# Exponent pipeline depth: five `leaky`/`wts` slots, a shorter mask ring, and a named ScalarE lookahead

A Trainium2 kernel in raw Bass, reviewed for correctness before it was run.

## The reference

~~~python
import numpy as np
import jax
import jax.numpy as jnp
def _softmax(x, axis=-1):
    return jax.nn.softmax(x, axis=axis)
def _gelu(x):
    return jax.nn.gelu(x, approximate=True)
def _silu(x):
    return jax.nn.silu(x)
def _sigmoid(x):
    return jax.nn.sigmoid(x)
def _layernorm(x, axis=-1, eps=1e-05):
    m = jnp.mean(x, axis=axis, keepdims=True)
    v = jnp.var(x, axis=axis, keepdims=True)
    return (x - m) / jnp.sqrt(v + eps)
def _scatter_add(tgt, idx, src, axis=0):
    return tgt.at[idx].add(src)
def _segment_sum(src, seg, n):
    return jax.ops.segment_sum(src, seg, n)
kernel_name = 'mk_adj_resnorm_d1_adj_r2_fb9445'
def setup_inputs(seed: int=0):
    np.random.seed(seed)
    _w = jnp.asarray
    def _rec_inputs():
        import jax
        import jax.numpy as jnp
        _gk = jax.random.key(seed)
        x = -9.806e-05 + 1 * jax.random.normal(jax.random.fold_in(_gk, 1), (4096, 64), jnp.float32)
        _w = (1.0 + jnp.arange(4096, dtype=jnp.float32)) ** (-0.5)
        _w = _w / _w.mean()
        _pij = jnp.clip(0.000488281 * _w[:, None] * _w[None, :], 0.0, 1.0)
        _a = jax.random.uniform(jax.random.fold_in(_gk, 2), (4096, 4096)) < _pij
        adj = _a.astype(jnp.int32)
        return (x, adj)
    x, adj = _rec_inputs()
    def _L0_gnn_setup():
        import jax, jax.numpy as jnp
        import numpy as np
        ALPHA = 0.2
        NEG_BIG = -9000000000000000.0
        key = jax.random.key(seed)
        k1, k2, k3, k4, k5 = jax.random.split(key, 5)
        N, M, F_in, F_out = (4096, 4096, 64, 64)
        item_embs = jax.random.normal(k1, (N, F_in), dtype=jnp.float32)
        entity_embs = jax.random.normal(k2, (M, F_in), dtype=jnp.float32)
        adj = jax.random.randint(k3, (N, M), 0, 2, dtype=jnp.int32)
        W = jax.random.normal(k4, (F_in, F_out), dtype=jnp.float32)
        a = jax.random.normal(k5, (2 * F_out, 1), dtype=jnp.float32)
        return {'item_embs': item_embs, 'entity_embs': entity_embs, 'adj': adj, 'W': W, 'a': a}
    _L0_gnn_all = _L0_gnn_setup()
    _L0_gnn_in = {k: v for k, v in _L0_gnn_all.items() if k in ('entity_embs', 'W', 'a')}
    del _L0_gnn_all
    return {'x': x, 'adj': adj, 'L0_gnn_entity_embs': _L0_gnn_in['entity_embs'], 'L0_gnn_W': _L0_gnn_in['W'], 'L0_gnn_a': _L0_gnn_in['a']}
def reference(x, adj, L0_gnn_entity_embs, L0_gnn_W, L0_gnn_a):
    import jax
    import jax.numpy as jnp
    def _L0_gnn_ref(item_embs, entity_embs, adj, W, a):
        import jax, jax.numpy as jnp
        import numpy as np
        ALPHA = 0.2
        NEG_BIG = -9000000000000000.0
        F_out = W.shape[1]
        Wh = item_embs @ W
        We = entity_embs @ W
        a1 = a[:F_out, 0]
        a2 = a[F_out:, 0]
        scores = (Wh @ a1)[:, None] + (We @ a2)[None, :]
        e = jnp.where(scores > 0, scores, ALPHA * scores)
        e = jnp.where(adj > 0, e, NEG_BIG)
        attention = jax.nn.softmax(e, axis=1)
        entity_emb_weighted = attention @ entity_embs
        h_prime = entity_emb_weighted + item_embs
        return jax.nn.elu(h_prime)
    x = _layernorm(x + _L0_gnn_ref(x, L0_gnn_entity_embs, adj, L0_gnn_W, L0_gnn_a), axis=-1)
    return x
_drawn_inputs = setup_inputs
def setup_inputs(seed=0):
    import zlib
    import numpy as np
    out = dict(_drawn_inputs(seed))
    spreads = {}
    factors = {}
    for name, (base, spread) in spreads.items():
        noise = np.random.default_rng([zlib.crc32(name.encode()), seed]).standard_normal(out[name].shape)
        drawn = base * np.exp(spread * noise) if base else spread * noise
        out[name] = jnp.asarray(drawn.astype(out[name].dtype))
    for name, factor in factors.items():
        out[name] = (out[name] * factor).astype(out[name].dtype)
    return out
~~~

## The kernel before

This version passed the check below.

~~~python
import numpy as np
import concourse.bass as bass
from concourse import mybir
from contextlib import ExitStack
P = 128
N, M, F = 4096, 4096, 64
SIZES = (4, 8, 8, 7, 5)
T = max(SIZES)
NG = len(SIZES)
TILE0 = [sum(SIZES[:g]) for g in range(NG)]
NT = N // P
NB = M // P
H = M // 2
HB = NB // 2
HALVES = [(g, f, t) for g in range(NG) for f in range(2) for t in range(SIZES[g])]
RING = 28
AHEAD = 4
SLOTS = 4
PARTS = 6
SUM_BLOCKS = 7
ACT_FIRST, ACT_LAST = 5, 3
LAG = 4
FA = F + 1
ALPHA = 0.2
BIG = 8192.0
EPS = 1e-5
def attention_layernorm(nc, x, adj, ent_blocks, turned_in, weights_in, out):
    fp32, bf16, i32 = mybir.dt.float32, mybir.dt.bfloat16, mybir.dt.int32
    ALU, ACT, AX = mybir.AluOpType, mybir.ActivationFunctionType, mybir.AxisListType
    def rows(a, g):
        part = a[P * TILE0[g]:P * (TILE0[g] + SIZES[g]), :]
        return part.rearrange("(p t) m -> p t m", p=P)
    ctx = ExitStack()
    with ctx:
        def sb(name, shape, dt):
            return ctx.enter_context(nc.sbuf_tensor(name, shape, dt))
        def sem(name):
            return ctx.enter_context(nc.semaphore(name))
        mask = sb("mask", [P, RING, H], bf16)
        qn = sb("qn", [P, M], bf16)
        found = sb("found", [P, H], bf16)
        pb = sb("pb", [P, N], fp32)
        ent_sb = sb("ent_sb", [P, NB, FA], fp32)
        x_sb = sb("x_sb", [P, T, F], fp32)
        leaky = sb("leaky", [P, SLOTS, P * T], fp32)
        wts = sb("wts", [P, SLOTS, P * T], fp32)
        diag = sb("diag", [P, 2, T, P], bf16)
        ident = sb("ident", [P, P], bf16)
        w_sb = sb("w_sb", [F, 2 * F + 2], fp32)
        a_rep = sb("a_rep", [F, 2, P], fp32)
        wa_rep = sb("wa_rep", [P, 2, P], fp32)
        wa2_row = sb("wa2_row", [P, F], fp32)
        onesf = sb("onesf", [P, P], fp32)
        identf = sb("identf", [P, P], fp32)
        acc_sb = sb("acc_sb", [FA, P * T], fp32)
        qcol = sb("qcol", [P, NB], fp32)
        q_hi = sb("q_hi", [P, NB], fp32)
        q_lo = sb("q_lo", [P, NB], fp32)
        pcol = sb("pcol", [P, NT], fp32)
        qm = sb("qm", [P, 2], fp32)
        qg = sb("qg", [P, 2], fp32)
        margin = sb("margin", [P, 1], fp32)
        qabs = sb("qabs", [P, 1], fp32)
        qrange = sb("qrange", [P, 1], fp32)
        qmin_neg = sb("qmin_neg", [P, 1], fp32)
        qmin = sb("qmin", [P, 1], fp32)
        qinv = sb("qinv", [P, 1], fp32)
        qoff = sb("qoff", [P, 1], fp32)
        top = sb("top", [P, 2, NT], fp32)
        empty = sb("empty", [P, NT], fp32)
        st = sb("st", [P, 4, T], fp32)
        ent_sum = sb("ent_sum", [P, FA], fp32)
        h = sb("h", [P, T, FA], fp32)
        e = sb("e", [P, T, F], fp32)
        y = sb("y", [P, T, F], fp32)
        total = sb("total", [P, T], fp32)
        minus1 = sb("minus1", [P, T], fp32)
        mean = sb("mean", [P, T], fp32)
        var = sb("var", [P, T], fp32)
        rstd = sb("rstd", [P, T], fp32)
        mhalf = sb("mhalf", [P, T], fp32)
        y_out = sb("y_out", [P, T, F], fp32)
        ent_wa2 = wts[:, 0:2, :].rearrange("p s (b f) -> p (s b) f", f=F)
        turned = mask[:, RING - 4:RING, :].rearrange("p t m -> p (t m)").bitcast(fp32)
        X = [ctx.enter_context(nc.psum_tensor(f"X{i}", [P, P * T], fp32)) for i in range(3)]
        acc = [ctx.enter_context(nc.psum_tensor(f"acc{i}", [P, 512], fp32)) for i in range(2)]
        bank = [X[i][:, 512 * k:512 * k + 512] for i in range(3) for k in range(2)] + [a[:, :] for a in acc]
        w_in = sem("w_in")
        cols_in = [sem(f"cols_in{k}") for k in range(2)]
        ent_in = sem("ent_in")
        adj_in = [sem(f"adj_in{i}") for i in range(AHEAD)]
        x_in = sem("x_in")
        out_done = sem("out_done")
        ident_done = sem("ident_done")
        const_done = sem("const_done")
        wa_zero = sem("wa_zero")
        wa_mm = sem("wa_mm")
        wa_done = sem("wa_done")
        rep_done = sem("rep_done")
        qcol_step = sem("qcol_step")
        qmax_done = sem("qmax_done")
        q_all = sem("q_all")
        q_step = sem("q_step")
        q_parts = sem("q_parts")
        scale_done = sem("scale_done")
        q_mm = sem("q_mm")
        p_mm = sem("p_mm")
        q_lo_rows = sem("q_lo_rows")
        q_hi_rows = sem("q_hi_rows")
        p_rows = sem("p_rows")
        pcol_mm = sem("pcol_mm")
        pcol_done = sem("pcol_done")
        sum_mm = sem("sum_mm")
        sum_done = sem("sum_done")
        top_done = sem("top_done")
        mask_done = sem("mask_done")
        act_mask_done = sem("act_mask_done")
        st_step = sem("st_step")
        diag_done = sem("diag_done")
        x_done = sem("x_done")
        leaky_done = sem("leaky_done")
        leaky_last_done = sem("leaky_last_done")
        z_done = sem("z_done")
        w_done = sem("w_done")
        w_used = sem("w_used")
        acc_free = sem("acc_free")
        sums_done = sem("sums_done")
        sums_free = sem("sums_free")
        ep_step = sem("ep_step")
        att_done = sem("att_done")
        elu_step = sem("elu_step")
        elu_done = sem("elu_done")
        y_done = sem("y_done")
        last_step = sem("last_step")
        last_att_done = sem("last_att_done")
        last_elu_done = sem("last_elu_done")
        last_var_done = sem("last_var_done")
        last_rstd_done = sem("last_rstd_done")
        last_done = sem("last_done")
        block = ctx.enter_context(nc.Block())
        SUMS = LAG + 3
        passes = []
        for g in range(NG):
            passes += [(g, b) for b in range(SUMS)] + [(g - 1, None)] * (g > 0) + [(g, b) for b in range(SUMS, NB)]
        passes.append((NG - 1, None))
        place = {at: n for n, at in enumerate(passes)}
        def slot(g, b):
            return X[place[g, b] % len(X)]
        def searched(g, b):
            return 0 if g + 1 == NG else -(-(b + 1) * 2 * SIZES[g + 1] // NB)
        qneg = top[:, 0, 0:NB]
        def sums_at(t):
            return slice(512 * (t // 4) + FA * (t % 4), 512 * (t // 4) + FA * (t % 4) + FA)
        def cols(g):
            return P * SIZES[g]
        def acc_parts(g):
            return [(a, min(512, cols(g) - 512 * a)) for a in range(-(-cols(g) // 512))]
        def by_act(n):
            g = HALVES[n][0]
            return n >= ACT_FIRST if g == 0 else n % 2 == 1 if g == 1 else n % 4 == 3 if g <= ACT_LAST else False
        def masks_of(act_ones, n):
            return sum(by_act(m) == act_ones for m in range(n + 1))
        def mask_made(engine, n):
            engine.wait_ge(act_mask_done if by_act(n) else mask_done, masks_of(by_act(n), n))
        def blocks_before(n):
            g, f, _ = HALVES[n]
            return NB * g + HB * (f + 1)
        def halves_before(g):
            return 2 * TILE0[g]
        @block.sync
        def _(sp):
            sp.dma_start(w_sb[:, :], weights_in).then_inc(w_in, 16)
            sp.dma_start(ent_sb[:, :, 0:F], ent_blocks).then_inc(ent_in, 16)
            for k in range(2):
                sp.dma_start(turned[:, H * k:H * k + H], turned_in[:, H * k:H * k + H]).then_inc(cols_in[k], 16)
            sp.dma_start(x_sb[:, 0:SIZES[0], :], rows(x, 0)).then_inc(x_in, 16)
            for g in range(NG):
                if g < NG - 1:
                    sp.wait_ge(y_done, g + 1)
                else:
                    sp.wait_ge(last_done, 1)
                sp.dma_start(rows(out, g), y_out[:, 0:SIZES[g], :]).then_inc(out_done, 16)
                if g + 1 < NG:
                    sp.dma_start(x_sb[:, 0:SIZES[g + 1], :], rows(x, g + 1)).then_inc(x_in, 16)
            sp.wait_ge(out_done, 16 * NG)
        @block.gpsimd
        def _(pool):
            pool.memset(ident[:, :], 0.0).then_inc(ident_done, 1)
            pool.memset(identf[:, :], 0.0).then_inc(ident_done, 1)
            pool.memset(minus1[:, :], -1.0).then_inc(ident_done, 1)
            pool.wait_ge(ident_done, 3)
            pool.affine_select(out=identf[:, :], in_=identf[:, :], compare_op=ALU.not_equal, fill=1.0,
                               base=0, pattern=[[-1, P]], channel_multiplier=1).then_inc(ident_done, 1)
            pool.affine_select(out=ident[:, :], in_=ident[:, :], compare_op=ALU.not_equal, fill=1.0,
                               base=0, pattern=[[-1, P]], channel_multiplier=1).then_inc(ident_done, 1)
            def load(n):
                g, f, t = HALVES[n]
                if n == RING - 4:
                    pool.wait_ge(pcol_mm, 2)
                if n >= RING and (n == RING or blocks_before(n - RING) != blocks_before(n - RING - 1)):
                    pool.wait_ge(x_done, blocks_before(n - RING))
                if n >= AHEAD:
                    mask_made(pool, n - AHEAD)
                pool.dma_start(mask[:, n % RING, :], rows(adj, g)[:, t, H * f:H * f + H]).then_inc(adj_in[n % AHEAD], 16)
            chained = [0]
            def chain(ins):
                chained[0] += 1
                ins.then_inc(ep_step, 1)
                pool.wait_ge(ep_step, chained[0])
            def add_up(total, src, n):
                width = F // 2
                while width:
                    to = e[:, 0:n, 0:width] if width > 1 else total[:, 0:n].unsqueeze(2)
                    chain(pool.tensor_tensor(to, src[:, 0:n, 0:width], src[:, 0:n, width:2 * width], ALU.add))
                    src, width = e, width // 2
            def finish(g, part):
                n = SIZES[g]
                y_g, e_g, x_gr = y[:, 0:n, :], e[:, 0:n, :], x_sb[:, 0:n, :]
                small = lambda a: a[:, 0:n]
                spread = lambda a: a[:, 0:n].unsqueeze(2).to_broadcast([P, n, F])
                if part == 0:
                    h_g, none = h[:, 0:n, 0:F], empty[:, TILE0[g]:TILE0[g] + n]
                    pool.wait_ge(diag_done, g + 1)
                    pool.wait_ge(sum_done, 1)
                    chain(pool.tensor_tensor(e_g, ent_sum[:, 0:F].unsqueeze(1).to_broadcast([P, n, F]),
                                             none.unsqueeze(2).to_broadcast([P, n, F]), ALU.mult))
                    chain(pool.tensor_scalar(small(total), none, float(M), 0.0, ALU.mult, ALU.add))
                    pool.wait_ge(sums_free, g + 1)
                    chain(pool.tensor_tensor(small(total).unsqueeze(2), small(total).unsqueeze(2), h[:, 0:n, F:FA], ALU.add))
                    chain(pool.tensor_tensor(h_g, h_g, e_g, ALU.add))
                    pool.wait_ge(x_in, 16 * (g + 1))
                    chain(pool.tensor_tensor(small(total), small(total), small(minus1), ALU.pow))
                    chain(pool.tensor_tensor(y_g, h_g, spread(total), ALU.mult))
                    pool.tensor_tensor(y_g, y_g, x_gr, ALU.add).then_inc(att_done, 1)
                elif part == 1:
                    pool.wait_ge(elu_done, g + 1)
                    chain(pool.tensor_tensor(y_g, y_g, e_g, ALU.add))
                    chain(pool.tensor_tensor(y_g, y_g, x_gr, ALU.add))
                elif part == 2:
                    add_up(mean, y, n)
                    chain(pool.tensor_scalar(small(mean), small(mean), 1.0 / F, 0.0, ALU.mult, ALU.add))
                elif part == 3:
                    chain(pool.tensor_tensor(y_g, y_g, spread(mean), ALU.subtract))
                    chain(pool.tensor_tensor(e_g, y_g, y_g, ALU.mult))
                elif part == 4:
                    add_up(var, e, n)
                    chain(pool.tensor_scalar(small(var), small(var), 1.0 / F, EPS, ALU.mult, ALU.add))
                    chain(pool.tensor_tensor(small(rstd), small(var), small(mhalf), ALU.pow))
                else:
                    if g >= 1:
                        pool.wait_ge(out_done, 16 * g)
                    pool.tensor_tensor(y_out[:, 0:n, :], y_g, spread(rstd), ALU.mult).then_inc(y_done, 1)
            pool.wait_ge(w_in, 16)
            pool.wait_ge(ent_in, 16)
            for n in range(AHEAD):
                load(n)
            pool.wait_ge(qmax_done, 2)
            pool.partition_all_reduce(qg[:, :], qm[:, :], P, bass.bass_isa.ReduceOp.max).then_inc(q_all, 1)
            parts = []
            for g in range(NG - 1):
                first = halves_before(g + 2) + searched(g + 1, SUMS) - 1 + AHEAD if g + 2 < NG else len(HALVES)
                parts += [(first + (part and part + 1), g, part) for part in range(PARTS)]
            for n in range(AHEAD, len(HALVES)):
                load(n)
                while parts[0][0] == n:
                    finish(*parts.pop(0)[1:])
            for _, g, part in parts:
                finish(g, part)
            n = SIZES[NG - 1]
            pool.wait_ge(last_var_done, 1)
            pool.tensor_tensor(rstd[:, 0:n], var[:, 0:n], mhalf[:, 0:n], ALU.pow).then_inc(last_rstd_done, 1)
        @block.scalar
        def _(act):
            act.wait_ge(const_done, 2)
            act.activation(rstd[:, :], mhalf[:, :], ACT.Exp)
            act.wait_ge(scale_done, 1)
            for c in range(4, 8):
                act.wait_ge(q_mm, c + 1)
                act.activation(qn[:, 512 * c:512 * c + 512], bank[c], ACT.Identity, bias=qoff[:, :],
                               scale=qinv[:, :]).then_inc(q_hi_rows, 1)
            for c in range(8):
                act.wait_ge(p_mm, c + 1)
                act.activation(pb[:, 512 * c:512 * c + 512], bank[c], ACT.Copy,
                               scale=1 - ALPHA).then_inc(p_rows, 1)
            act.wait_ge(p_rows, 8)
            act.wait_ge(q_parts, 1)
            def signs(n):
                part = mask[:, n % RING, :]
                act.wait_ge(adj_in[n % AHEAD], 16 * (n // AHEAD + 1))
                act.activation(part, part, ACT.Sign).then_inc(act_mask_done, 1)
            def weights(g, b):
                part = wts[:, b % SLOTS, 0:cols(g)]
                act.wait_ge(z_done, NB * g + b + 1)
                act.activation(part, part, ACT.Exp, bias=q_lo[:, b:b + 1]).then_inc(w_done, 1)
            def relus(g, b):
                act.activation(leaky[:, b % SLOTS, 0:cols(g)], pb[:, P * TILE0[g]:P * TILE0[g] + cols(g)], ACT.Relu,
                               bias=q_hi[:, b:b + 1]).then_inc(leaky_done, 1)
            def elu(g):
                y_g, e_g = y[:, 0:SIZES[g], :], e[:, 0:SIZES[g], :]
                act.wait_ge(att_done, g + 1)
                act.activation(e_g, y_g, ACT.Relu, scale=-1.0).then_inc(elu_step, 1)
                act.wait_ge(elu_step, 2 * g + 1)
                act.activation(e_g, e_g, ACT.Exp, scale=-1.0).then_inc(elu_step, 1)
                act.activation(y_g, y_g, ACT.Relu)
                act.wait_ge(elu_step, 2 * g + 2)
                act.activation(e_g, e_g, ACT.Copy, bias=-1.0).then_inc(elu_done, 1)
            def take_acc(g):
                act.wait_ge(w_used, NB * g + NB)
                if g:
                    act.wait_ge(sums_done, g)
                for a, n in acc_parts(g):
                    ins = act.activation(acc_sb[:, 512 * a:512 * a + n], acc[a][0:FA, 0:n], ACT.Copy)
                ins.then_inc(acc_free, 1)
            def take_sums(g):
                act.wait_ge(sums_done, g + 1)
                for k in range(0, SIZES[g], 4):
                    n = min(4, SIZES[g] - k)
                    ins = act.activation(h[:, k:k + n, :].rearrange("p t f -> p (t f)"),
                                         slot(g, None)[:, 128 * k:128 * k + FA * n], ACT.Copy)
                ins.then_inc(sums_free, 1)
            for n in range(halves_before(1)):
                if by_act(n):
                    signs(n)
            for g in range(NG):
                for b in range(NB):
                    if g and b == SLOTS:
                        take_acc(g - 1)
                    if g and b == 2 * SLOTS:
                        take_sums(g - 1)
                    if g and b == 4 * SLOTS:
                        elu(g - 1)
                    for n in range(searched(g, b - 1), searched(g, b)):
                        if by_act(halves_before(g + 1) + n):
                            signs(halves_before(g + 1) + n)
                    if b >= SLOTS:
                        weights(g, b - SLOTS)
                    elif g:
                        weights(g - 1, NB + b - SLOTS)
                    if g < NG - 1:
                        relus(g, b)
            for b in range(NB - SLOTS, NB):
                weights(NG - 1, b)
            take_acc(NG - 1)
            act.wait_ge(last_att_done, 1)
            e_last = e[:, 0:SIZES[NG - 1], :]
            act.activation(e_last, e_last, ACT.Exp).then_inc(last_elu_done, 1)
        @block.vector
        def _(dve):
            def clamp(n):
                part = mask[:, n % RING, :]
                dve.wait_ge(adj_in[n % AHEAD], 16 * (n // AHEAD + 1))
                dve.tensor_scalar(part, part, 1.0, 0.0, ALU.min, ALU.max).then_inc(mask_done, 1)
            dve.memset(onesf[:, :], 1.0).then_inc(const_done, 1)
            dve.memset(mhalf[:, :], -0.5).then_inc(const_done, 1)
            dve.memset(wa_rep[:, :, :], 0.0).then_inc(wa_zero, 1)
            dve.memset(ent_sb[:, :, F:FA], 1.0).then_inc(const_done, 1)
            dve.wait_ge(const_done, 1)
            dve.wait_ge(w_in, 16)
            dve.tensor_tensor(a_rep[:, :, :], onesf[0:F, :].unsqueeze(1).to_broadcast([F, 2, P]),
                              w_sb[:, 2 * F:2 * F + 2].unsqueeze(2).to_broadcast([F, 2, P]), ALU.mult).then_inc(rep_done, 1)
            dve.wait_ge(wa_mm, 1)
            dve.wait_ge(wa_zero, 1)
            dve.tensor_copy(wa_rep[0:F, 0, :], bank[0][0:F, P:2 * P]).then_inc(wa_done, 1)
            dve.tensor_copy(wa_rep[F:2 * F, 1, :], bank[0][F:2 * F, 0:P]).then_inc(wa_done, 1)
            dve.tensor_copy(wa2_row[:, :], bank[0][:, 2 * P:2 * P + F]).then_inc(wa_done, 1)
            dve.wait_ge(wa_done, 3)
            dve.wait_ge(ent_in, 16)
            dve.tensor_tensor(ent_wa2[:, :, :], ent_sb[:, :, 0:F], wa2_row[:, :].unsqueeze(1).to_broadcast([P, NB, F]),
                              ALU.mult).then_inc(qcol_step, 1)
            dve.wait_ge(qcol_step, 1)
            dve.tensor_reduce(qcol[:, :], ent_wa2[:, :, :], AX.X, ALU.add).then_inc(qcol_step, 1)
            dve.wait_ge(qcol_step, 2)
            dve.tensor_reduce(qm[:, 0:1], qcol[:, :], AX.X, ALU.max).then_inc(qmax_done, 1)
            dve.tensor_scalar(qneg, qcol[:, :], -1.0, None, ALU.mult).then_inc(q_step, 1)
            dve.wait_ge(q_step, 1)
            dve.tensor_reduce(qm[:, 1:2], qneg, AX.X, ALU.max).then_inc(qmax_done, 1)
            dve.tensor_scalar(q_hi[:, :], qcol[:, :], 1 - ALPHA, None, ALU.mult)
            dve.tensor_scalar(q_lo[:, :], qcol[:, :], ALPHA, None, ALU.mult).then_inc(q_parts, 1)
            dve.wait_ge(q_all, 1)
            dve.tensor_tensor(qabs[:, :], qg[:, 0:1], qg[:, 1:2], ALU.max)
            dve.tensor_tensor(qrange[:, :], qg[:, 0:1], qg[:, 1:2], ALU.add).then_inc(q_step, 1)
            dve.wait_ge(q_step, 2)
            dve.tensor_scalar(margin[:, :], qrange[:, :], 0.01, 1e-6, ALU.mult, ALU.add).then_inc(q_step, 1)
            dve.wait_ge(q_step, 3)
            dve.scalar_tensor_tensor(margin[:, :], qabs[:, :], 1e-4, margin[:, :], ALU.mult, ALU.add).then_inc(q_step, 1)
            dve.wait_ge(q_step, 4)
            dve.tensor_tensor(qmin_neg[:, :], qg[:, 1:2], margin[:, :], ALU.add)
            dve.scalar_tensor_tensor(qrange[:, :], margin[:, :], 2.0, qrange[:, :], ALU.mult, ALU.add).then_inc(q_step, 1)
            dve.wait_ge(q_step, 5)
            dve.reciprocal(qinv[:, :], qrange[:, :]).then_inc(q_step, 1)
            dve.tensor_scalar(qmin[:, :], qmin_neg[:, :], -1.0, None, ALU.mult)
            dve.wait_ge(q_step, 6)
            dve.tensor_tensor(qoff[:, :], qmin_neg[:, :], qinv[:, :], ALU.mult).then_inc(scale_done, 1)
            clamp(0)
            for i in range(2):
                dve.wait_ge(q_mm, 2 * i + 2)
                dve.tensor_scalar(qn[:, 1024 * i:1024 * i + 1024], X[i][:, :], qmin_neg[:, :], qinv[:, :], ALU.add,
                                  ALU.mult).then_inc(q_lo_rows, 1)
            dve.wait_ge(q_lo_rows, 2)
            def search(n):
                if n + 1 < len(HALVES) and not by_act(n + 1):
                    clamp(n + 1)
                g, f, t = HALVES[n]
                mask_made(dve, n)
                if n:
                    dve.wait_ge(top_done, n)
                dve.tensor_tensor_reduce(out=found[:, :], in0=mask[:, n % RING, :], in1=qn[:, H * f:H * f + H],
                                         scale=1.0, scalar=0.0, op0=ALU.mult, op1=ALU.max,
                                         accum_out=top[:, f, TILE0[g] + t:TILE0[g] + t + 1]).then_inc(top_done, 1)
            def make_diag(g):
                m = SIZES[g]
                s = slice(TILE0[g], TILE0[g] + m)
                n = 6 * g
                dve.wait_ge(top_done, halves_before(g) + 2 * m)
                dve.tensor_tensor(st[:, 3, 0:m], top[:, 0, s], top[:, 1, s], ALU.max).then_inc(st_step, 1)
                dve.wait_ge(st_step, n + 1)
                dve.tensor_scalar(empty[:, s], st[:, 3, 0:m], 0.0, None, ALU.is_le)
                dve.tensor_scalar(st[:, 0, 0:m], st[:, 3, 0:m], qrange[:, :], qmin[:, :], ALU.mult, ALU.add).then_inc(st_step, 1)
                dve.wait_ge(st_step, n + 2)
                dve.tensor_tensor(st[:, 1, 0:m], st[:, 0, 0:m], pcol[:, s], ALU.add).then_inc(st_step, 1)
                dve.wait_ge(st_step, n + 3)
                dve.tensor_scalar(st[:, 2, 0:m], st[:, 1, 0:m], 0.0, 1 - ALPHA, ALU.max, ALU.mult).then_inc(st_step, 1)
                dve.wait_ge(st_step, n + 4)
                dve.scalar_tensor_tensor(st[:, 2, 0:m], st[:, 0, 0:m], ALPHA, st[:, 2, 0:m], ALU.mult, ALU.add).then_inc(st_step, 1)
                dve.wait_ge(st_step, n + 5)
                dve.tensor_scalar(st[:, 3, 0:m], st[:, 2, 0:m], -1.0, BIG, ALU.mult, ALU.add).then_inc(st_step, 1)
                dve.wait_ge(st_step, n + 6)
                dve.tensor_tensor(diag[:, g % 2, 0:m], ident[:, :].unsqueeze(1).to_broadcast([P, m, P]),
                                  st[:, 3, 0:m].unsqueeze(2).to_broadcast([P, m, P]), ALU.mult).then_inc(diag_done, 1)
            def leaky_last(b):
                g = NG - 1
                dve.wait_ge(z_done, NB * g + b - SLOTS + 1)
                dve.tensor_scalar(leaky[:, b % SLOTS, 0:cols(g)], pb[:, P * TILE0[g]:P * TILE0[g] + cols(g)],
                                  q_hi[:, b:b + 1], 0.0, ALU.add, ALU.max).then_inc(leaky_last_done, 1)
            def exponents(g, b):
                i, n = NB * g + b, cols(g)
                if i >= SLOTS:
                    dve.wait_ge(w_used, i - SLOTS + 1)
                dve.wait_ge(x_done, i + 1)
                if g < NG - 1:
                    dve.wait_ge(leaky_done, i + 1)
                else:
                    dve.wait_ge(leaky_last_done, b + 1)
                dve.scalar_tensor_tensor(wts[:, i % SLOTS, 0:n], slot(g, b)[:, 0:n], -BIG, leaky[:, i % SLOTS, 0:n],
                                         ALU.add, ALU.add).then_inc(z_done, 1)
            def finish_last():
                g, n = NG - 1, SIZES[NG - 1]
                y_g, e_g, x_gr = y[:, 0:n, :], e[:, 0:n, :], x_sb[:, 0:n, :]
                spread = lambda a: a[:, 0:n].unsqueeze(2).to_broadcast([P, n, F])
                chained = [0]
                def chain(ins):
                    chained[0] += 1
                    ins.then_inc(last_step, 1)
                    dve.wait_ge(last_step, chained[0])
                dve.wait_ge(y_done, g)
                dve.wait_ge(sums_done, g + 1)
                for t in range(n):
                    row = TILE0[g] + t
                    ins = dve.scalar_tensor_tensor(h[:, t, :], ent_sum[:, :], empty[:, row:row + 1],
                                                   slot(g, None)[:, sums_at(t)], ALU.mult, ALU.add)
                chain(ins)
                chain(dve.reciprocal(total[:, 0:n], h[:, 0:n, F]))
                dve.wait_ge(x_in, 16 * (g + 1))
                chain(dve.tensor_tensor(y_g, h[:, 0:n, 0:F], spread(total), ALU.mult))
                chain(dve.tensor_tensor(y_g, y_g, x_gr, ALU.add))
                dve.tensor_scalar(e_g, y_g, 0.0, None, ALU.min).then_inc(last_att_done, 1)
                chain(dve.scalar_tensor_tensor(y_g, y_g, 0.0, x_gr, ALU.max, ALU.add))
                dve.wait_ge(last_elu_done, 1)
                chain(dve.scalar_tensor_tensor(y_g, e_g, -1.0, y_g, ALU.add, ALU.add))
                chain(dve.tensor_reduce(mean[:, 0:n], y_g, AX.X, ALU.add))
                chain(dve.scalar_tensor_tensor(y_g, spread(mean), -1.0 / F, y_g, ALU.mult, ALU.add))
                chain(dve.tensor_tensor(e_g, y_g, y_g, ALU.mult))
                chain(dve.tensor_reduce(var[:, 0:n], e_g, AX.X, ALU.add))
                dve.tensor_scalar(var[:, 0:n], var[:, 0:n], 1.0 / F, EPS, ALU.mult, ALU.add).then_inc(last_var_done, 1)
                dve.wait_ge(last_rstd_done, 1)
                dve.wait_ge(out_done, 16 * g)
                dve.tensor_tensor(y_out[:, 0:n, :], y_g, spread(rstd), ALU.mult).then_inc(last_done, 1)
            def supertile(g):
                if g == NG - 1:
                    leaky_last(0)
                for b in range(NB):
                    for n in range(searched(g, b - 1), searched(g, b)):
                        search(halves_before(g + 1) + n)
                        if n == 2 * SIZES[g + 1] - 1:
                            make_diag(g + 1)
                    if g == NG - 1 and b + 1 < NB:
                        leaky_last(b + 1)
                    exponents(g, b)
            for n in range(2 * SIZES[0]):
                if n == SIZES[0]:
                    dve.wait_ge(q_hi_rows, 4)
                search(n)
            dve.wait_ge(pcol_mm, 1)
            dve.tensor_copy(pcol[:, 0:SIZES[0]], acc[0][:, 512 - NT:512 - NT + SIZES[0]]).then_inc(pcol_done, 1)
            dve.wait_ge(pcol_done, 1)
            make_diag(0)
            dve.wait_ge(pcol_mm, 2)
            dve.tensor_copy(pcol[:, SIZES[0]:NT], acc[1][:, 512 - NT + SIZES[0]:512]).then_inc(pcol_done, 1)
            dve.wait_ge(sum_mm, 1)
            dve.tensor_reduce(ent_sum[:, :], acc[1][:, 0:FA * SUM_BLOCKS].rearrange("p (b f) -> p f b", f=FA),
                              AX.X, ALU.add).then_inc(sum_done, 1)
            for g in range(NG):
                supertile(g)
            finish_last()
        @block.tensor
        def _(pe):
            pe.wait_ge(w_in, 16)
            pe.wait_ge(rep_done, 1)
            pe.matmul(bank[0][:, 0:2 * P], w_sb[:, 0:2 * F], a_rep[:, :, :].rearrange("f k m -> f (k m)"), start=True, stop=True)
            pe.matmul(bank[0][:, 2 * P:2 * P + F], a_rep[:, 1, :], w_sb[:, 0:F], start=True, stop=True).then_inc(wa_mm, 1)
            pe.wait_ge(wa_done, 3)
            for c in range(8):
                if c % 4 == 0:
                    pe.wait_ge(cols_in[c // 4], 16)
                pe.matmul(bank[c], wa_rep[:, 0, :], turned[:, 512 * c:512 * c + 512], start=True, stop=True).then_inc(q_mm, 1)
            for c in range(8):
                if c < 4:
                    pe.wait_ge(q_lo_rows, c // 2 + 1)
                else:
                    pe.wait_ge(q_hi_rows, c - 3)
                pe.matmul(bank[c], wa_rep[:, 1, :], turned[:, 512 * c:512 * c + 512], start=True, stop=True).then_inc(p_mm, 1)
            def p_cols(a, first, last):
                for t in range(first, last):
                    ins = pe.matmul(acc[a][:, 512 - NT + t:512 - NT + t + 1], turned[:, P * t:P * t + P], wa_rep[:, 1, 0:1], start=True, stop=True)
                ins.then_inc(pcol_mm, 1)
            pe.wait_ge(p_rows, 7)
            p_cols(0, 0, SIZES[0])
            pe.wait_ge(p_rows, 8)
            pe.wait_ge(ent_in, 16)
            pe.wait_ge(const_done, 3)
            for b in range(0, NB, SUM_BLOCKS):
                k = min(SUM_BLOCKS, NB - b)
                ins = pe.matmul(acc[1][:, 0:FA * k], onesf[:, :], ent_sb[:, b:b + k, :].rearrange("p b f -> p (b f)"),
                                start=(b == 0), stop=(b + k >= NB))
            ins.then_inc(sum_mm, 1)
            p_cols(1, SIZES[0], NT)
            pe.wait_ge(pcol_done, 1)
            pe.wait_ge(ident_done, 5)
            def slot_free(g, b):
                n = place[g, b] - len(X)
                if n >= 0:
                    before, block = passes[n]
                    if block is None:
                        pe.wait_ge(sums_free, before + 1)
                    else:
                        pe.wait_ge(z_done, NB * before + block + 1)
            def turn(g, b):
                first = halves_before(g) + SIZES[g] * (b // HB)
                slot_free(g, b)
                for t in range(SIZES[g]):
                    ins = pe.matmul(slot(g, b)[:, P * t:P * t + P],
                                    mask[:, (first + t) % RING, P * (b % HB):P * (b % HB) + P],
                                    diag[:, g % 2, t, :], start=True, stop=True)
                ins.then_inc(x_done, 1)
            def weigh(g, b):
                i = NB * g + b
                pe.wait_ge(w_done, i + 1)
                if g and b == 0:
                    pe.wait_ge(acc_free, g)
                for a, n in acc_parts(g):
                    ins = pe.matmul(acc[a][0:FA, 0:n], ent_sb[:, b, :], wts[:, i % SLOTS, 512 * a:512 * a + n],
                                    start=(b == 0), stop=(b == NB - 1))
                ins.then_inc(w_used, 1)
            def turn_back(g):
                pe.wait_ge(acc_free, g + 1)
                slot_free(g, None)
                for t in range(SIZES[g]):
                    ins = pe.transpose(slot(g, None)[:, sums_at(t)],
                                       acc_sb[:, P * t:P * t + P], identf[0:FA, 0:FA])
                ins.then_inc(sums_done, 1)
            for g in range(NG):
                pe.wait_ge(diag_done, g + 1)
                for b in range(NB):
                    turn(g, b)
                    if g and b == SUMS - 1:
                        turn_back(g - 1)
                    if b >= LAG:
                        weigh(g, b - LAG)
                    elif g:
                        weigh(g - 1, NB + b - LAG)
            for b in range(NB - LAG, NB):
                weigh(NG - 1, b)
            turn_back(NG - 1)
def kernel(x, adj, L0_gnn_entity_embs, L0_gnn_W, L0_gnn_a):
    import concourse.bacc as bacc
    from concourse.bass_utils import run_bass_kernel_spmd
    x, adj, ent = np.asarray(x), np.asarray(adj), np.asarray(L0_gnn_entity_embs)
    w, a = np.asarray(L0_gnn_W), np.asarray(L0_gnn_a)
    parts = [x[P * a:P * (a + n)].reshape(P, n, F).transpose(2, 1, 0).reshape(F, P * n) for a, n in zip(TILE0, SIZES)]
    xT = np.concatenate(parts, axis=1)
    ent_blocks = ent.reshape(NB, P, F).transpose(1, 0, 2)
    turned_in = np.concatenate([ent.T, xT], axis=0)
    weights_in = np.concatenate([w.T, w.T, a.reshape(2, F).T], axis=1)
    arrays = {"x": x, "adj": adj, "ent_blocks": ent_blocks, "turned_in": turned_in, "weights_in": weights_in}
    arrays = {k: np.ascontiguousarray(v) for k, v in arrays.items()}
    nc = bacc.Bacc("TRN2", target_bir_lowering=False, num_devices=1)
    args = {k: nc.dram_tensor(f"{k}_dram", v.shape, mybir.dt.from_np(v.dtype), kind="ExternalInput").ap()
            for k, v in arrays.items()}
    out = nc.dram_tensor("out_dram", (N, F), mybir.dt.float32, kind="ExternalOutput").ap()
    attention_layernorm(nc, **args, out=out)
    r = run_bass_kernel_spmd(nc, [{f"{k}_dram": v for k, v in arrays.items()}], core_ids=[0])
    return r.results[0]["out_dram"]
~~~

## The change

The change deepens the pipeline between the leaky-ReLU tiles, the exponent tiles and the weighting matmuls from four slots to five, so that ScalarE can run one block further ahead of VectorE. The mask ring shrinks from 28 to 26 halves to pay for the extra slots in SBUF. The ScalarE schedule gets its own constant `AHEAD_LEAKY`. The points where it takes the sums and runs the ELU become explicit block numbers, now that they no longer follow from `SLOTS`.

~~~diff
--- before.py
+++ after.py
@@ -12,14 +12,15 @@
 NB = M // P
 H = M // 2
 HB = NB // 2
 HALVES = [(g, f, t) for g in range(NG) for f in range(2) for t in range(SIZES[g])]
-RING = 28
+RING = 26
 AHEAD = 4
-SLOTS = 4
+SLOTS = 5
 PARTS = 6
 SUM_BLOCKS = 7
 ACT_FIRST, ACT_LAST = 5, 3
+AHEAD_LEAKY = 5
 LAG = 4
 FA = F + 1
 ALPHA = 0.2
 BIG = 8192.0
@@ -322,24 +323,24 @@
                 if by_act(n):
                     signs(n)
             for g in range(NG):
                 for b in range(NB):
-                    if g and b == SLOTS:
+                    if g and b == AHEAD_LEAKY:
                         take_acc(g - 1)
-                    if g and b == 2 * SLOTS:
+                    if g and b == 8:
                         take_sums(g - 1)
-                    if g and b == 4 * SLOTS:
+                    if g and b == 16:
                         elu(g - 1)
                     for n in range(searched(g, b - 1), searched(g, b)):
                         if by_act(halves_before(g + 1) + n):
                             signs(halves_before(g + 1) + n)
-                    if b >= SLOTS:
-                        weights(g, b - SLOTS)
+                    if b >= AHEAD_LEAKY:
+                        weights(g, b - AHEAD_LEAKY)
                     elif g:
-                        weights(g - 1, NB + b - SLOTS)
+                        weights(g - 1, NB + b - AHEAD_LEAKY)
                     if g < NG - 1:
                         relus(g, b)
-            for b in range(NB - SLOTS, NB):
+            for b in range(NB - AHEAD_LEAKY, NB):
                 weights(NG - 1, b)
             take_acc(NG - 1)
             act.wait_ge(last_att_done, 1)
             e_last = e[:, 0:SIZES[NG - 1], :]
~~~

## The check

The check is the build for the chip, then a run in the instruction-level simulator with its race detector on. The run must end, and the outputs must be finite and agree with the reference within bounds. The ways it can end:

A. it passes
B. a data race: two accesses to the same memory (SBUF, PSUM or DRAM) that nothing orders, a PSUM bank conflict among them
C. a semaphore race: a wait that different increments can meet, or an increment or clear that is not ordered with a wait and can change what the wait sees
D. deadlock or hang: instructions wait on each other for ever, whether the build finds the cycle, the simulator stops, or the run times out
E. NaN or inf turns up in an output or on the way
F. wrong values: finite, but they differ from the reference by more than the check allows
G. a read of memory that was never written or still holds another tile's data, or an access out of bounds
H. the build refuses the kernel: no space, an operand or instruction that the hardware rules do not allow, or a check of the builder such as low-precision accumulation
I. the chip stops the program with an error

## The review, before the run

**Space.** `mask` loses 2 × 4096 B per partition. `leaky` and `wts` gain 4096 B each, so the total is unchanged. `ent_wa2` still uses 2 × 1024 fp32 = 32 × 64. `turned` is the last four ring slots (22..25), and `if n == RING - 4` still makes load 22 wait for `pcol_mm` 2. Safe.

**Mask ring of 26.** Load n waits for `x_done >= blocks_before(n - 26)`.
- In group 1, block 18, DVE clamps half 34. That load needs half 8, so `x_done` 48; DVE has already passed `x_done` 50.
- In group 2, block 20, half 50 needs half 24, so `x_done` 80; at least 84 have passed.
- In group 3 the highest half needed is 37, so 96, which is already met.

No cycle here. A turn also follows the searches of its group through `diag_done`, so reuse is ordered.

**ScalarE order.**
- `take_acc(g-1)` at block 5 follows `weights(g-1, 31)` at block 4. PE issues `weigh(g-1, 31)` at its block 3.
- PE `weigh(g, 0)` at block 4 waits for `acc_free`, given at ACT block 5. Nothing there waits for PE work at or behind that `weigh(g, 0)`.
- `take_sums` at 8 needs `turn_back` at PE block 6, which needs `w_done` of block 1, from ACT block 6. Fine.
- `elu` at 16 is unchanged.

No deadlock found. No semaphore gains a second producer.

**Slot indices, the least trusted place.** Two index forms are mixed. `exponents` and `weigh` use `i % SLOTS` with `i = NB * g + b`. `weights` uses `wts[:, b % SLOTS, ...]`, and `relus` and `leaky_last` write `leaky[:, b % SLOTS, ...]`. With four slots, 32 % 4 = 0 and both forms agree. With five, 32 % 5 = 2, so they agree only in group 0.

Group 0 is sound. `relus(0, b)` overwrites slot b % 5 after `weights(0, b-5)` has waited for `z_done >= b-4`, which is the read by `exponents(0, b-5)`.

The group boundary is not:
- At g=1, b=0, ACT runs `weights(0, 27)`, whose wait is `z_done >= 28`. Then `relus(1, 0)` writes `leaky[:, 0, 0:1024]`.
- The preceding reader of slot 0 is `exponents(0, 30)` (30 % 5 = 0). It reads `leaky[:, 0, 0:512]` and raises `z_done` to 31.
- ACT has waited only for 28, so the write is not held behind that read.
- In the other direction, `exponents(0, 30)` waits for `leaky_done` 31, `w_used` 26 and `x_done` 31. `relus(1, 0)` is `leaky_done` increment 33. Its mask wait reaches only `signs(23)`, issued at ACT block (0, 30).

So a ScalarE write and a VectorE read of the same bytes have no order either way. With `i % SLOTS`, `relus(1, 0)` would use slot 2, whose last reader is block 27, exactly what `z_done >= 28` covers.

More follows. `exponents(1, 0)` has i = 32, so it reads `leaky` slot 2 and writes `wts` slot 2, while `relus(1, 0)` filled slot 0 and `weights(1, 0)` exponentiates `wts` slot 0. Slot 2 may hold `relus(0, 27)`, whose columns 512..1023 group 0 never wrote, or `relus(1, 2)`, again unordered. PE would then weigh tiles whose exponential went to another slot. Values would be wrong or NaN as well.

`exponents(1, 0)` needs `leaky_done` 33 and follows `exponents(0, 30)` on DVE. Both sides of the slot 0 conflict are therefore executed before any unwritten column can be read, and the race detector should report first.

**Numerics.** Formulas, scales and PSUM bank rotation are untouched.

Chances: A 0.03, B 0.83, C 0.01, D 0.02, E 0.03, F 0.04, G 0.03, H 0.01, I 0.00.

Forecast: B

## The result

The version failed with a data race.

~~~text
RaceCondition: Single-core race (core 0)
WRITE(leaky) without proper synchronization with prior op WRITE(leaky) which is Activation instruction #81, but this WRITE is only synchronized with Activation instructions through #74.
Prior Instruction I-587 : ACT Activation out=[dt.float32@leaky_set:[[5120, 128], [1, 512]]] in=[dt.float32@pb_set:[[4096, 128], [1, 512]], dt.float32@q_hi_set+30:[[32, 128], [1, 1]], 1, 0] func=ActivationFunctionType.Relu  update:S[leaky_done]++1
Current Instruction I-593 : ACT Activation out=[dt.float32@leaky_set:[[5120, 128], [1, 1024]]] in=[dt.float32@pb_set+512:[[4096, 128], [1, 1024]], dt.float32@q_hi_set:[[32, 128], [1, 1]], 1, 0] func=ActivationFunctionType.Relu  update:S[leaky_done]++1
~~~

## The repair

A later version passed the same check. Against the failing version:

~~~diff
--- before.py
+++ after.py
@@ -290,11 +290,11 @@
                 act.wait_ge(adj_in[n % AHEAD], 16 * (n // AHEAD + 1))
                 act.activation(part, part, ACT.Sign).then_inc(act_mask_done, 1)
             def weights(g, b):
-                part = wts[:, b % SLOTS, 0:cols(g)]
+                part = wts[:, (NB * g + b) % SLOTS, 0:cols(g)]
                 act.wait_ge(z_done, NB * g + b + 1)
                 act.activation(part, part, ACT.Exp, bias=q_lo[:, b:b + 1]).then_inc(w_done, 1)
             def relus(g, b):
-                act.activation(leaky[:, b % SLOTS, 0:cols(g)], pb[:, P * TILE0[g]:P * TILE0[g] + cols(g)], ACT.Relu,
+                act.activation(leaky[:, (NB * g + b) % SLOTS, 0:cols(g)], pb[:, P * TILE0[g]:P * TILE0[g] + cols(g)], ACT.Relu,
                                bias=q_hi[:, b:b + 1]).then_inc(leaky_done, 1)
             def elu(g):
                 y_g, e_g = y[:, 0:SIZES[g], :], e[:, 0:SIZES[g], :]
@@ -431,7 +431,7 @@
             def leaky_last(b):
                 g = NG - 1
                 dve.wait_ge(z_done, NB * g + b - SLOTS + 1)
-                dve.tensor_scalar(leaky[:, b % SLOTS, 0:cols(g)], pb[:, P * TILE0[g]:P * TILE0[g] + cols(g)],
+                dve.tensor_scalar(leaky[:, (NB * g + b) % SLOTS, 0:cols(g)], pb[:, P * TILE0[g]:P * TILE0[g] + cols(g)],
                                   q_hi[:, b:b + 1], 0.0, ALU.add, ALU.max).then_inc(leaky_last_done, 1)
             def exponents(g, b):
                 i, n = NB * g + b, cols(g)
~~~

## Which parts matter

Each of these was run through the same check:

- only the part of the repair at lines 293 to 293 (from `part = wts[:, b % SLOTS, 0:cols(g)]`) of the failing version: failed with a data race, as before
- only the part of the repair at lines 297 to 297 (from `act.activation(leaky[:, b % SLOTS, 0:cols(g)], pb[:, P * TILE0[g]:P * `) of the failing version: produced NaN or inf ("NonfiniteError: dt.float32@wts_set:[[5120, 128], [1, 1024]]_acted has 5 nonfinite elements, 0.003814697265625%")
- only the part of the repair at lines 434 to 434 (from `dve.tensor_scalar(leaky[:, b % SLOTS, 0:cols(g)], pb[:, P * TILE0[g]:P`) of the failing version: failed with a data race, as before
- the repair without its part at lines 293 to 293 (from `part = wts[:, b % SLOTS, 0:cols(g)]`) of the failing version: produced NaN or inf ("NonfiniteError: dt.float32@wts_set:[[5120, 128], [1, 1024]]_acted has 5 nonfinite elements, 0.003814697265625%")
- the repair without its part at lines 297 to 297 (from `act.activation(leaky[:, b % SLOTS, 0:cols(g)], pb[:, P * TILE0[g]:P * `) of the failing version: failed with a data race, as before
- the repair without its part at lines 434 to 434 (from `dve.tensor_scalar(leaky[:, b % SLOTS, 0:cols(g)], pb[:, P * TILE0[g]:P`) of the failing version: failed with a data race ("RaceCondition: Single-core race (core 0) / WRITE(leaky) without proper synchronization with prior op READ(leaky) which is DVE instruction #369, but this WRITE is only synchronized with DVE instructions through #368. / Prior Instruction I-1936 : DVE TensorScalarPtr wait:S[leaky_done]>=126 out=[dt.float32@wts_set:[[5120, 128], [1, 896]]] in=[dt.float32@X2_set:[[1024, 128], [1, 896]], -8192, dt.float32@leaky_set:[[5120, 128], [1, 896]]] op0=AluOpType.add reverse0=False op1=AluOpType.add reverse1=False apply_transpose=False is_tensor_scalar_addr=False is_sca")

## Why

**The fault.** The tiles `leaky` and `wts` are indexed in two ways. `exponents` and `weigh` use `i % SLOTS` with `i = NB * g + b`. `weights`, `relus` and `leaky_last` use `b % SLOTS`. With `SLOTS = 4` and `NB = 32` both give the same slot, because 32 % 4 = 0. With `SLOTS = 5`, 32 % 5 = 2, so the two rotations differ from group 1 on, and the `b` rotation breaks at the group boundary.

**The message.** The prior instruction reads `q_hi_set+30` and writes 512 columns of slot 0, so it is `relus(0, 30)` (30 % 5 = 0). The current one reads `pb_set+512` and `q_hi_set`, and writes 1024 columns of slot 0, so it is `relus(1, 0)`. Just before it, ScalarE runs `weights(0, 27)`, which waits for `z_done` 28. That value comes from `exponents(0, 27)`, which had waited for `leaky_done` 28. The chain therefore reaches back to `relus(0, 27)`.

The numbers agree, counting ScalarE instructions from 1.
- Sixteen precede the block loop: 1 warm-up, 4 `qn`, 8 `pb` and 3 signs.
- Up to `relus(0, 27)` there are 28 relus, 23 weights and 7 signs, which makes #74.
- Up to `relus(0, 30)` there are 31, 26 and 8, which makes #81.

The wait covers the block five back, `relus(0, 27)`, which used slot 2. The wrong index reuses a slot filled two blocks back.

**The repair.** All three lines move to `(NB * g + b) % SLOTS`, and the runs show that each is needed.
- `relus` removes the reported race. `relus(1, 0)` now takes slot 2, last read by block 27, which `z_done` 28 covers. Without this line the race stays as before.
- `weights` removes a different fault of the same origin. Without it ScalarE exponentiates a slot that VectorE did not just fill, and the run stops on 5 nonfinite elements. The printed tile is slot 0 with 1024 columns, which fits `weights(1, 0)`.
- `leaky_last` removes a later race. Without it the prior read waits for `leaky_done` 126, so it is `exponents(3, 29)` in slot 125 % 5 = 0. `leaky_last(0)` also takes slot 0 but waits only for `z_done` 124. With the repair it takes slot 128 % 5 = 3, last read by i = 123, which is what 124 covers.

This is a cure: no wait was added, and each tile is now written, transformed and read in one slot. `RING`, `AHEAD_LEAKY` and the literal block numbers 8 and 16 stayed as they were in the passing version.

**Not settled.** No run shows why the write-write pair was reported before `exponents(0, 30)`'s read of the same slot. The source of the nonfinite values is not printed either. Slots 0 and 1 of `wts` once held the `ent_wa2` scratch, whose exponential could overflow, but that is inference.

## On a chip

Yes, it would do harm: by the code, from group 1 on ScalarE and VectorE would work on different slots for the same block, so the weights would be wrong whatever the timing. The reported write-write pair alone is probably harmless, since the Trainium skill's page "TensorE: Matmul & The Clock Gate" calls the ScalarE queue strict FIFO. The same early write can also overwrite a tile that VectorE has yet to read, and the skill's "Trainium Architecture — The Big Picture" treats unsynchronised access by independent engines as a real hazard; nothing shown ran on a chip.

## The review in hindsight

The review was right in letter, cause and place. The deciding step was "With five, 32 % 5 = 2, so they agree only in group 0", followed by working out the first block of group 1: `relus(1, 0)` writes slot 0 behind a wait for `z_done` 28, while the slot's last use is block 30. It also gave the correct alternative, slot 2, which is what the repair uses.

One small gap remains. For the slot 0 race it named only the VectorE read by `exponents(0, 30)` as the other side. The tool reported the earlier ScalarE write, `relus(0, 30)`. The same wait leaves both uncovered, because `z_done` 28 reaches back only to `relus(0, 27)`, so listing every earlier access to the slot, same-engine writes included, would have shown that pair too.

The review also said that values would be wrong or NaN as well, and expected the race to be reported first. The failing version stopped at the race. The runs that keep the `weights` line unrepaired but fix `relus` do stop on nonfinite values, in a `wts` tile. The case of unwritten `leaky` columns was not seen in any run.

## What to carry to other kernels

When a buffer count changes, find every modulo that uses it and check that all of them count the same running index. With more than one group, a per-group index names the same slot as a running index in every group only if the group length is a multiple of the count, as 32 is of 4 and is not of 5. At each group boundary, compare the block that the wait covers with the block that last used the slot, and include earlier writes by the same engine. Repair all the users together: here each line left out failed on its own, one of them with nonfinite values instead of a race.
